# A change to a kernel

A Trainium2 kernel in raw Bass. Each change is traced through the code before it is run; then its result is given, and at the end why.

## The inputs

From the reference program:

~~~python
kernel_name = 'mk_pixart_resid_d1_seqx_r4_7f76ab'
~~~

The reference program's inputs, by name, type and shape:

~~~text
x: float32 [32, 128, 512]
ctx_2048: float32 [32, 128, 512]
itok_B_779_1933: int32 [32]
L0_ffn_router_w: float32 [512, 8]
L0_ffn_gate_up_w: float32 [8, 512, 512]
L0_ffn_down_w: float32 [8, 256, 512]
L0_ffn_shared_gate_w: float32 [512, 256]
L0_ffn_shared_up_w: float32 [512, 256]
L0_ffn_shared_down_w: float32 [256, 512]
~~~

## The kernel

This version passes the check below. Parts that the changes do not touch are left out, as marked.

~~~python
from contextlib import ExitStack
import numpy as np
import concourse.bass as bass
# ... lines 4 to 9 stand in the diff
ACT = mybir.ActivationFunctionType
AX = mybir.AxisListType
P = 128
B, ROWS, L = 32, 128, 512
H, DH = 8, 16
SETS, HS = 2, 4
KT = L // P
# ... lines 17 to 24 left out
STACK = len(Q_PART) * DH
SLOT = 32
LN_EPS = 1e-5
SCALE = 1.0 / (64 ** 0.5 * float(np.log(20)))
T = B * ROWS
D = L
E, F = 8, 256
TOP = 2
DC = D // P
FC = F // P
TILES = T * TOP // P + E - 1
def live(n, count=B):
    return 0 <= n < count if isinstance(n, int) else True
def run_steps(eng, step, first, lo, hi, last, ring=2):
    for b in range(first, lo):
        step(b, b % ring)
    with eng.Fori(0, (hi - lo) // ring) as i:
        b = eng.snap(i * ring + lo)
        for k in range(ring):
            step(b + k, (lo + k) % ring)
    for b in range(hi, last + 1):
        step(b, b % ring)
# ... lines 47 to 51 left out
def wait_apart(nc, dve, semaphore, value, mark, slot=1):
    dve.wait_ge(semaphore, value)
# ... lines 54 to 56 left out
def drain_ring(eng, sems, count, inc=16):
# ... lines 58 to 61 left out
def attention(nc, x, ctx_in, lengths, x2_dram, keep):
# ... lines 63 to 66 left out
    with ExitStack() as ctx:
        sb = lambda name, shape, dt: ctx.enter_context(nc.sbuf_tensor(name, shape, dt))
        ps = lambda name, shape, dt: ctx.enter_context(nc.psum_tensor(name, shape, dt))
        sem = lambda name: ctx.enter_context(nc.semaphore(name))
# ... lines 71 to 102 left out
        ident = keep["ident"]
# ... lines 104 to 106 left out
        turn_ps = ps("turn_ps", [P, L], F32)
# ... lines 108 to 147 left out
        def _(sp):
# ... lines 149 to 190 left out
            def load_parts(t, p):
# ... lines 192 to 196 left out
                sp.dma_start(rden_rows[:, p], at(rden_dram, t).rearrange("h (o f) -> h o f", o=1)
                             .broadcast_to([H, DH, L])).then_inc(parts_loaded[p], 16)
# ... lines 199 to 201 left out
            def clear_rows(t):
                if isinstance(t, int) and t == 0:
# ... lines 204 to 210 stand in the diff
                if live(b + 1):
                    load_stack(b + 1, 1 - p, 1)
# ... lines 213 to 233 left out
                for dst, src in loads.get(b, ()) if isinstance(b, int) else ():
                    sp.dma_start(dst, src).then_inc(keep["weights_loaded"], 16)
# ... lines 236 to 239 left out
        def _(pool):
            nc.gpsimd.memset(ident[:, :], 0.0).then_inc(consts, 1)
# ... lines 242 to 248 left out
            def split(t, p, src, slot, rest, hi_count, done):
# ... lines 250 to 252 left out
                nc.gpsimd.tensor_tensor(second, src[:, p], first, ALU.subtract).then_inc(split_steps, 1)
                if live(t - 1):
                    pool.wait_ge(done, t)
                nc.gpsimd.tensor_tensor(rest[:, :], src[:, p], first, ALU.subtract).then_inc(split_steps, 1)
                pool.wait_ge(split_steps, n + 2)
                nc.gpsimd.tensor_tensor(third, rest[:, :], second, ALU.subtract).then_inc(done, 1)
            def split_max(t, p, s):
                n = 2 * t + s
                value = neg_max[:, p, HS * KT * s:HS * KT * (s + 1)]
# ... lines 262 to 290 left out
        def _(dve):
# ... lines 292 to 297 left out
            nc.vector.tensor_scalar(len_scale[:, :], len_ln[:, :], SCALE, None, ALU.mult).then_inc(len_ready, 1)
# ... lines 299 to 314 left out
            def norm_scale(t, p):
                dve.wait_ge(rstd_ready, t + 1)
                col = len_scale[:, t:t + 1] if isinstance(t, int) else len_scale[:, bass.ds(t, 1)]
                nc.vector.tensor_tensor(q_scale[:, :], rstd[:, :], col, ALU.mult).then_inc(norm_steps, 1)
            def norm_apply(t, p):
# ... lines 320 to 322 left out
                nc.vector.tensor_scalar(q_norm[:, p], x_in[:, p], moments[:, 0:1], q_scale[:, :],
                                        ALU.subtract, ALU.mult).then_inc(q_normed, 1)
# ... lines 325 to 327 left out
            def invert(t, p):
# ... lines 329 to 331 left out
                nc.vector.reciprocal(rden[:, p], den[:, p]).then_inc(rden_ready, 1)
# ... lines 333 to 336 left out
            def max_first(t, p, s):
                if not (isinstance(t, int) and t == 0):
                    dve.wait_ge(nm_turned, 2 * t + s - 1)
                dve.wait_ge(max_done, PAIRS * t + PAIRS // 2 * (s + 1))
                nc.vector.tensor_copy(nm_split[:, s, 0], neg_max[:, p, HS * KT * s:HS * KT * (s + 1)])\
# ... lines 342 to 347 stand in the diff
                for i in range(PAIRS):
                    if live(b + 1):
                        row_max(b + 1, 1 - p, i)
                    if live(b + 1) and i % (PAIRS // 2) == PAIRS // 2 - 1:
# ... lines 352 to 360 stand in the diff
            nc.scalar.activation(len_ln[:, :], len_f[:, :], ACT.Ln).then_inc(len_ready, 1)
            def copy_v(t, p):
# ... lines 363 to 367 left out
                nc.scalar.activation(v_t[:, p, :, :, 0:DH], turn_ps[:, :].rearrange(
                    "k (t d h) -> k t h d", t=KT, h=H), ACT.Copy).then_inc(v_copied, 1)
# ... lines 370 to 381 left out
            def copy_o(t, p, s):
# ... lines 383 to 385 left out
                nc.scalar.activation(o_sb[:, p, s], o_ps[:, :], ACT.Copy).then_inc(o_copied, 1)
# ... lines 387 to 406 left out
        def _(pe):
# ... lines 408 to 412 left out
            def turn_v(t, p):
                turn_free(t, 2 * t)
                pe.wait_ge(ctx_loaded[p], landed(t, p))
                for k in range(KT):
                    last = nc.tensor.transpose(turn_ps[:, k * P:(k + 1) * P], ctx_sb[:, p, k * P:(k + 1) * P],
# ... lines 418 to 426 left out
            def scores_for_max(t, p, h, pair):
# ... lines 428 to 432 left out
                for c in range(2):
                    q0 = (2 * pair + c) * P
                    last = nc.tensor.matmul(smax_ps[:, i % 2, c], stack[0:STACK, p, 0, h, q0:q0 + P],
# ... lines 436 to 448 left out
            def attend(t, p, s, g, half):
# ... lines 450 to 457 left out
                for j in range(HS):
                    last = nc.tensor.matmul(o_ps[SLOT * j:SLOT * (j + 1), cols], v_t[:, p, g, HS * s + j, :],
# ... lines 460 to 462 left out
                if half == 1:
                    last.then_inc(pv_done, 1)
# ... lines 465 to 484 left out
                            turn_v(b + 1, 1 - p)
# ... lines 486 to 493 stand in the diff
        sem = lambda name: ctx.enter_context(nc.semaphore(name))
        x2_in = sb("r_x2_in", [P, RING, D], F32)
        xn = sb("r_xn", [P, 2, D], F32)
        xt = sb("r_xt", [P, 2, DC, P], F32)
# ... lines 498 to 502 left out
        rstd = sb("r_rstd", [P, 1], F32)
# ... lines 504 to 515 stand in the diff
        xt_copied = sem("r_xt_copied")
# ... lines 517 to 523 left out
        def _(sp):
            def step(t, p):
# ... lines 526 to 528 left out
                if isinstance(t, int) and 4 <= t < 4 + E:
                    sp.dma_start(keep["down"][:, t - 4], down_w[t - 4].rearrange("(c p) n -> p c n", p=P))\
                        .then_inc(down_loaded, 16)
            run_steps(sp, step, 0, 12, 32, 31, RING)
            sp.wait_ge(down_loaded, 16 * E)
# ... lines 534 to 547 stand in the diff
            def norm_moments(t):
                wait_apart(nc, dve, steps, 3 * t + 1, mark)
                nc.vector.bn_aggr(moments[:, :], stats[:, :]).then_inc(steps, 1)
            def norm_var(t):
                dve.wait_ge(steps, 3 * t + 2)
                nc.vector.tensor_scalar(var_eps[:, :], moments[:, 1:2], LN_EPS, None, ALU.add).then_inc(steps, 1)
            def norm_apply(t, p):
# ... lines 555 to 557 left out
                nc.vector.tensor_scalar(xn[:, p % 2], x2_in[:, p],
                                        moments[:, 0:1], rstd[:, :], ALU.subtract, ALU.mult).then_inc(normed, 1)
# ... lines 560 to 571 left out
            def step(b, p):
# ... lines 573 to 583 left out
                if old:
# ... lines 585 to 593 stand in the diff
                    act.wait_ge(logits_done, t - 1)
                nc.scalar.activation(xt[:, p], turn_ps[:, p].rearrange("k (c t) -> k c t", c=DC), ACT.Copy)\
                    .then_inc(xt_copied, 1)
            def keep_xn(t, p):
                nc.scalar.activation(keep["xn"][:, column(t), :], xn[:, p:p + 1], ACT.Copy).then_inc(xn_kept, 1)
            def copy_logits(t, p):
                act.wait_ge(logits_done, t + 1)
                if live(t - 2):
                    act.wait_ge(top_steps, 2 * (t - 1))
# ... lines 603 to 613 stand in the diff
                pe.wait_ge(normed, t + 1)
                if live(t - 2):
                    pe.wait_ge(xt_copied, t - 1)
                for c in range(DC):
                    last = nc.tensor.transpose(turn_ps[:, p, c * P:(c + 1) * P], xn[:, p, c * P:(c + 1) * P],
                                               keep["ident"][:, :])
                last.then_inc(turned, 1)
            def router(t, p):
                if isinstance(t, int) and t == 0:
                    pe.wait_ge(keep["weights_loaded"], keep["weights_count"])
                pe.wait_ge(xt_copied, t + 1)
                if live(t - 2):
                    pe.wait_ge(logits_copied, t - 1)
                for c in range(DC):
# ... lines 628 to 633 stand in the diff
                if live(b - 1):
                    router(b - 1, 1 - p)
            run_steps(pe, step, 0, 4, 32, 32)
EARLY = 18
PLAN_END = 5
class SharedExpert:
    def __init__(self, nc, ctx, name, tile_of, count, keep):
        sb = lambda part, shape: ctx.enter_context(nc.sbuf_tensor(f"{name}_{part}", shape, F32))
        ps = lambda part, shape: ctx.enter_context(nc.psum_tensor(f"{name}_{part}", shape, F32))
# ... lines 643 to 650 stand in the diff
        self.ht_ps = ps("ht_ps", [P, 2, 512])
        self.down_ps = ps("down_ps", [P, 2, D])
# ... lines 653 to 658 stand in the diff
        self.hid_turned = sem("hid_turned")
# ... lines 660 to 664 left out
    def scalar_step(self, act, j, p):
        if live(j, self.count):
            self.silu(act, j, p)
        if live(j + 1, self.count):
            self.copy_xt(act, j + 1)
        if live(j + 2, self.count):
            self.place_x(j + 2)
# ... lines 672 to 689 stand in the diff
        if live(j - 1):
# ... lines 691 to 700 stand in the diff
        if live(j + 1, self.count):
# ... lines 702 to 704 left out
        if live(j - 1, self.count):
            self.down(pe, j - 1, 1 - p)
        if live(j, self.count):
            self.turn_hidden(pe, j, p)
# ... lines 709 to 715 stand in the diff
        last.then_inc(self.turned, 1)
    def gate_up(self, pe, j, p):
# ... lines 718 to 726 stand in the diff
        if live(j - 2):
# ... lines 728 to 734 stand in the diff
        if live(j - 2):
            pe.wait_ge(self.acc_done, j - 1)
        for c in range(FC):
            last = self.nc.tensor.matmul(self.down_ps[:, p], self.hid_t[:, c], self.keep["shared_down"][:, c],
                                         start=(c == 0), stop=(c == FC - 1))
        last.then_inc(self.down_done, 1)
def dispatch(nc, x2_dram, acc_dram, keep):
# ... lines 742 to 744 left out
    xn = keep["xn"]
    rows_dram = keep["rows_dram"]
    with ExitStack() as ctx:
        sb = lambda name, shape, dt: ctx.enter_context(nc.sbuf_tensor(name, shape, dt))
        ps = lambda name, shape, dt: ctx.enter_context(nc.psum_tensor(name, shape, dt))
        sem = lambda name: ctx.enter_context(nc.semaphore(name))
# ... lines 751 to 756 left out
        ones = sb("p_ones", [P, P], BF16)
        before = sb("p_before", [P, P], BF16)
        chosen = sb("p_chosen", [P, TOP, B, E], BF16)
        either = sb("p_either", [P, B, E], BF16)
        count = sb("p_count", [P, B, E], F32)
        pos = sb("p_pos", [P, TOP, B], F32)
        over = sb("p_over", [P, E, MAXT], BF16)
        tiles = sb("p_tiles", [P, E], F32)
        ends = sb("p_ends", [P, 2, E], F32)
# ... lines 766 to 771 stand in the diff
        upto, place = (scaled[:, SLOTS - 1, k].rearrange("p (a b e) -> p a b e", a=2, b=B) for k in range(TOP))
# ... lines 773 to 779 left out
        row_scaled = sem("s_row_scaled")
        scattered = [sem(f"s_scattered{k}") for k in range(SLOTS)]
        tile_of = lambda j: j + EARLY - PLAN_END if isinstance(j, int) and j < PLAN_END else j - PLAN_END
        shared = SharedExpert(nc, ctx, "s", tile_of, EARLY, keep)
        block = ctx.enter_context(nc.Block())
        @block.sync
        def _(sp):
            def load(j, p):
                if isinstance(j, int) and RING <= j < RING + PLAN_END:
                    sp.wait_ge(acc_written, 16 * (j - RING + 1))
                elif live(j - RING):
                    sp.wait_ge(shared.acc_done, j - RING + 1)
                sp.dma_start(x2[:, p], at(x2_dram, tile_of(j))).then_inc(x2_loaded[p], 16)
            def write(j, p):
                sp.wait_ge(shared.acc_done, j + 1)
# ... lines 795 to 805 left out
        def _(pool):
            nc.gpsimd.iota(iota_e[:, :], pattern=[[1, E]], base=0, channel_multiplier=0).then_inc(iotas, 1)
            nc.gpsimd.iota(iota_k[:, :], pattern=[[P, MAXT]], base=0, channel_multiplier=0).then_inc(iotas, 1)
            nc.gpsimd.iota(iota_t[:, :], pattern=[[1, TILES]], base=0, channel_multiplier=0).then_inc(iotas, 1)
            nc.gpsimd.memset(ones[:, :], 1.0).then_inc(masks, 1)
# ... lines 811 to 814 left out
            for t in range(B):
                pool.wait_ge(row_scaled, TOP * (t + 1))
# ... lines 817 to 823 left out
        def _(dve):
            V = nc.vector
            done = [0]
            def then(instruction):
                done[0] += 1
                instruction.then_inc(chain, 1)
                dve.wait_ge(chain, done[0])
# ... lines 831 to 867 left out
            def plan_places(now):
                then(V.tensor_tensor(place[:, 0], upto[:, now], count[:, :, :], ALU.subtract))
                then(V.tensor_tensor(place[:, 1], place[:, 0], starts[:, :, :].broadcast_to([P, B, E]), ALU.add))
                then(V.tensor_tensor(place[:, 0], place[:, 1], plan_ps[:, 0].rearrange("p (b e) -> p b e", b=B),
                                     ALU.add))
            def plan_pick(k):
                then(V.tensor_tensor(upto[:, k], chosen[:, k], place[:, 0], ALU.mult))
                then(V.tensor_reduce(pos[:, k], upto[:, k], AX.X, ALU.add))
                then(V.tensor_copy(keep["place"][:, :, k], pos[:, k]))
            def plan_owners(cur):
# ... lines 878 to 884 stand in the diff
                    dve.wait_ge(prob_done, 1)
                if not (isinstance(n, int) and n == 0):
                    dve.wait_ge(scattered[slot], 16 * TOP * n)
# ... lines 888 to 894 stand in the diff
                if isinstance(j, int) and j < PLAN_END:
                    total = x2[:, p:p + 1]
                else:
                    dve.wait_ge(row_scaled, TOP * (j - PLAN_END + 1))
                    total = xn[:, column(tile_of(j)), :]
# ... lines 900 to 907 stand in the diff
                step(b, p)
# ... lines 909 to 914 stand in the diff
            now = plan_running_counts()
# ... lines 916 to 920 left out
            for k in range(TOP):
# ... lines 922 to 927 stand in the diff
            nc.scalar.activation(keep["prob"][:, :, :], keep["top_val"][:, :, :], ACT.Sigmoid).then_inc(prob_done, 1)
            shared.scalar_start()
            run_steps(act, lambda j, p: shared.scalar_step(act, j, p), -1, 3, EARLY - 3, EARLY - 1)
        @block.tensor
        def _(pe):
            def rank():
# ... lines 934 to 937 left out
                nc.tensor.matmul(plan_ps[:, 1], ones[:, :], flags, start=True, stop=True).then_inc(ranked, 1)
# ... lines 939 to 941 left out
def experts(nc, y_dram, keep):
    RING = 4
    rows = keep["rows_dram"].rearrange("(i p) d -> i p d", p=P)
    N = TILES
    with ExitStack() as ctx:
        sb = lambda name, shape, dt: ctx.enter_context(nc.sbuf_tensor(name, shape, dt))
# ... lines 948 to 954 stand in the diff
        y = sb("e_y", [P, 2, D], F32)
        turn_ps = ps("e_turn_ps", [P, D], F32)
        gu_ps = ps("e_gu_ps", [P, 2, 2 * F], F32)
        ht_ps = ps("e_ht_ps", [P, 2, 512], F32)
        down_ps = ps("e_down_ps", [P, 2, D], F32)
# ... lines 960 to 965 stand in the diff
        hid_turned = sem("e_hid_turned")
        hid_copied = sem("e_hid_copied")
        down_done = sem("e_down_done")
        y_done = sem("e_y_done")
# ... lines 970 to 972 left out
        def _(sp):
            def step(i, p):
# ... lines 975 to 978 left out
                if live(i, N):
                    sp.wait_ge(y_done, i + 1)
                    sp.dma_start(at(y_dram, i), y[:, p % 2]).then_inc(y_written[p % 2], 16)
            run_steps(sp, step, -3, 4, N - 3, N - 1, RING)
            drain_ring(sp, y_written, N)
        @block.vector
        def _(dve):
            def hidden(t, p):
                dve.wait_ge(gated, t + 1)
# ... lines 988 to 993 stand in the diff
                    dve.wait_ge(down_done, t - 1)
                nc.vector.tensor_copy(hid_t[:, p], ht_ps[:, p, 0:F].rearrange("k (c t) -> k c t", c=FC))\
                    .then_inc(hid_copied, 1)
            def copy_y(t, p):
# ... lines 998 to 1030 stand in the diff
            def owner(t):
                return pe.value_load(keep["owner"][0:1, column(t)], min_val=0, max_val=E - 1)
# ... lines 1033 to 1039 stand in the diff
                last.then_inc(turned, 1)
            def gate_up(t, p):
                e = owner(t)
# ... lines 1043 to 1052 stand in the diff
                if live(t - 2, N):
                    pe.wait_ge(hid_copied, t - 1)
                for c in range(FC):
                    last = nc.tensor.transpose(ht_ps[:, p, c * P:(c + 1) * P], hid[:, p, c * P:(c + 1) * P],
                                               keep["ident"][:, :])
                last.then_inc(hid_turned, 1)
            def down(t, p):
                e = owner(t)
                pe.wait_ge(hid_copied, t + 1)
                if live(t - 2, N):
                    pe.wait_ge(y_done, t - 1)
                for c in range(FC):
                    last = nc.tensor.matmul(down_ps[:, p], hid_t[:, p, c],
                                            keep["down_flat"][:, bass.ds(e * (FC * D) + c * D, D)],
                                            start=(c == 0), stop=(c == FC - 1))
                last.then_inc(down_done, 1)
# ... lines 1069 to 1078 left out
def combine(nc, x2_dram, acc_dram, y_dram, out, keep):
    RING = 4
    Y_RING = 2 * RING
    LATE = B - EARLY
    total = keep["xn"]
    y_rows = y_dram.rearrange("i p d -> (i p) d")
    with ExitStack() as ctx:
        sb = lambda name, shape, dt: ctx.enter_context(nc.sbuf_tensor(name, shape, dt))
        sem = lambda name: ctx.enter_context(nc.semaphore(name))
# ... lines 1088 to 1095 left out
        shared = SharedExpert(nc, ctx, "c", lambda j: j + EARLY, LATE, keep)
        block = ctx.enter_context(nc.Block())
        @block.sync
        def _(sp):
            def load(j, p):
                if live(j - RING):
                    sp.wait_ge(shared.acc_done, j - RING + 1)
                sp.dma_start(x2[:, p], at(x2_dram, EARLY + j)).then_inc(x2_loaded[p], 16)
            def write(t):
                sp.wait_ge(out_done, t + 1)
                sp.dma_start(at(out, t), total[:, column(t), :]).then_inc(out_written, 16)
# ... lines 1107 to 1127 left out
        def _(dve):
            def accumulate(j, p):
                dve.wait_ge(shared.down_done, j + 1)
                dve.wait_ge(x2_loaded[p], landed(j, p, 16, RING))
                nc.vector.tensor_tensor(total[:, column(EARLY + j), :], x2[:, p:p + 1],
                                        shared.down_ps[:, p % 2:p % 2 + 1], ALU.add).then_inc(shared.acc_done, 1)
            def finish(t, p, late):
                dve.wait_ge(gathered[p], landed(t, p, 32, Y_RING))
                nc.vector.tensor_tensor(y[:, p, 0], y[:, p, 0], y[:, p, 1], ALU.add).then_inc(summed, 1)
                if late:
                    dve.wait_ge(shared.acc_done, t - EARLY + 1)
                dve.wait_ge(summed, t + 1)
# ... lines 1140 to 1152 stand in the diff
        @block.scalar
        def _(act):
            shared.scalar_start()
            run_steps(act, lambda j, p: shared.scalar_step(act, j, p), -1, 3, LATE - 3, LATE - 1)
# ... lines 1157 to 1159 left out
def program(nc, x, ctx_2048, itok_B_779_1933, router_w, gate_up_w, down_w, shared_gate_w, shared_up_w,
            shared_down_w, out):
    scr = lambda name, shape: nc.dram_tensor(name, shape, F32, kind="Internal").ap()
    x2_dram = scr("x2_dram", [B, P, D])
    acc_dram = scr("acc_dram", [PLAN_END, P, D])
# ... lines 1165 to 1188 stand in the diff
        attention(nc, x, ctx_2048, itok_B_779_1933, x2_dram, keep)
        keep["top_val"] = sb("top_val_all", [P, B, TOP], F32)
        keep["top_idx"] = sb("top_idx_all", [P, B, TOP], F32)
# ... lines 1192 to 1197 stand in the diff
            keep["down"] = down_flat[:, :].rearrange("p (e c n) -> p e c n", e=E, c=FC)
            route(nc, x2_dram, down_w, keep)
# ... lines 1200 to 1223 left out
~~~

## The check

Each version is built for the chip and then run in the instruction-level simulator with its race detector on. The run must end, and the outputs must be finite and agree with the reference within bounds. A version can fail by a data race, a semaphore race, a deadlock, NaN or inf, wrong values, a read of memory that it has not written, or a refusal by the build. The simulator fills memory that was never written with NaN and refuses most reads of bytes that still belong to an earlier tile.

## Change 1, to the kernel above

~~~diff
--- before.py
+++ after.py
@@ -4,6 +4,7 @@
 from concourse import mybir
 F32 = mybir.dt.float32
 BF16 = mybir.dt.bfloat16
+F16 = mybir.dt.float16
 I32 = mybir.dt.int32
 U32 = mybir.dt.uint32
 ALU = mybir.AluOpType
@@ -204,7 +205,7 @@
                     sp.wait_ge(consts, 6)
                 sp.dma_start(at(keep["rows_dram"].rearrange("(b r) d -> b r d", b=B), t), zeros[:, :])\
                     .then_inc(zeros_written, 16)
-            loads = {b: [] for b in (0, 1, 2, 3, 4, 29, 30, 31, 32)}
+            loads = {b: [] for b in (0, 1, 2, 3)}
             for n, load_of in enumerate(keep["weight_loads"]):
                 loads[list(loads)[n % len(loads)]].append(load_of)
             def step(b, p):
@@ -342,6 +343,11 @@
                     .then_inc(nm_first, 1)
             between = {0: (k_first, norm_stats), 1: (norm_moments, norm_var), 3: (norm_scale, norm_apply),
                        4: (q_first,)}
+            def weight_max(c):
+                dve.wait_ge(keep["weights_loaded"], keep["weights_count"])
+                chunk = chunk_32(keep["gate_up"], c)
+                nc.vector.tensor_reduce(keep["chunk_max"][:, column(c)], chunk, AX.X, ALU.max,
+                                        apply_absolute_value=True)
             def step(b, p):
                 if isinstance(b, int) and b == -1:
                     nc.vector.memset(stack[STACK:STACK + PARTS, :, 1, :, :], 1.0).then_inc(shift_ones, 1)
@@ -352,9 +358,16 @@
                         max_first(b + 1, 1 - p, i // (PAIRS // 2))
                     for part in between.get(i, ()) if live(b + 2) else ():
                         part(b + 2, p)
+                    if i == 9 and (not isinstance(b, int) or FIRST_MAX <= b < B):
+                        weight_max(b)
+                    if i > 9 and isinstance(b, int) and B - 3 <= b < B:
+                        n = 6 * (b - B + 3) + i - 10
+                        if n < FIRST_MAX + CHUNKS - B:
+                            weight_max(n if n < FIRST_MAX else B + n - FIRST_MAX)
                     if i == 12 and live(b - 1):
                         invert(b - 1, 1 - p)
-            run_steps(dve, step, -2, 3, 29, 32)
+            FIRST_MAX = 5
+            run_steps(dve, step, -2, FIRST_MAX, 29, 32)
         @block.scalar
         def _(act):
             act.wait_ge(len_ready, 1)
@@ -486,8 +499,21 @@
             run_steps(pe, step, -1, 1, 31, 32)
 def column(t):
     return slice(t, t + 1) if isinstance(t, int) else bass.ds(t, 1)
+EXPERTS = E + 1
+CHUNKS = EXPERTS * DC
+X_SCALE = 512.0
+W_TOP = 8192.0
+SCALE_STEPS = 17
+WHOLE = ((0, 0), (0, 1), (1, 0))
+def chunk_32(w, c):
+    return w[:, c * 2 * F:(c + 1) * 2 * F] if isinstance(c, int) else w[:, bass.ds(c * 2 * F, 2 * F)]
+def chunk_16(w, c, part):
+    at_ = c * 4 * F + part * 2 * F
+    return w[:, at_:at_ + 2 * F] if isinstance(c, int) else w[:, bass.ds(at_, 2 * F)]
 def route(nc, x2_dram, down_w, keep):
     RING = 4
+    w32 = keep["gate_up"]
+    w16 = keep["gate_up_16"]
     with ExitStack() as ctx:
         sb = lambda name, shape, dt: ctx.enter_context(nc.sbuf_tensor(name, shape, dt))
         ps = lambda name, shape, dt: ctx.enter_context(nc.psum_tensor(name, shape, dt))
@@ -504,12 +530,28 @@
         logits = sb("r_logits", [P, 2, E], F32)
         top_val = sb("r_top_val", [P, 2, 8], F32)
         top_idx = sb("r_top_idx", [P, 2, 8], U32)
+        ones = sb("r_ones", [P, P], F32)
+        col_max = sb("r_col_max", [P, EXPERTS], F32)
+        top_w = sb("r_top_w", [EXPERTS, 1], F32)
+        pow_tmp = sb("r_pow_tmp", [EXPERTS, 3], F32)
+        powers = sb("r_powers", [EXPERTS, 2], F32)
+        diagonal = sb("r_diagonal", [EXPERTS, 2, EXPERTS], F32)
+        chunk_scale = sb("r_chunk_scale", [P, EXPERTS, DC], F32)
+        staged = sb("r_staged", [P, 2, 2 * F], F32)
+        pause = sb("r_pause", [1, 4], F32)
+        scale_ps = ps("r_scale_ps", [P, 512], F32)
         turn_ps = ps("r_turn_ps", [P, 2, D], F32)
         logit_ps = ps("r_logit_ps", [P, 2, 512], F32)
         x2_loaded = [sem(f"x2_loaded{k}") for k in range(RING)]
         down_loaded = sem("down_loaded")
         steps = sem("r_norm_steps")
         power_ready = sem("r_power_ready")
+        pause_ready = sem("r_pause_ready")
+        scale_steps = sem("r_scale_steps")
+        scale_turned = sem("r_scale_turned")
+        staged_ready = sem("r_staged_ready")
+        high_ready = sem("r_high_ready")
+        low_ready = sem("r_low_ready")
         rstd_ready = sem("r_rstd_ready")
         normed = sem("r_normed")
         turned = sem("r_turned")
@@ -534,14 +576,53 @@
         @block.gpsimd
         def _(pool):
             nc.gpsimd.memset(power[:, :], -0.5).then_inc(power_ready, 1)
+            nc.gpsimd.memset(ones[:, :], 1.0).then_inc(power_ready, 1)
             pool.wait_ge(power_ready, 1)
+            def low_part(c, p):
+                pool.wait_ge(high_ready, c + 1)
+                nc.gpsimd.tensor_tensor(chunk_16(w16, c, 1), staged[:, p], chunk_16(w16, c, 0), ALU.subtract)\
+                    .then_inc(low_ready, 1)
             def step(t, p):
                 pool.wait_ge(steps, 3 * t + 3)
                 nc.gpsimd.tensor_tensor(rstd[:, :], var_eps[:, :], power[:, :], ALU.pow).then_inc(rstd_ready, 1)
-            run_steps(pool, step, 0, 0, 32, 31)
+                if live(t - 1):
+                    low_part(t - 1, 1 - p)
+            run_steps(pool, step, 0, 2, 32, 31)
+            for c in range(B - 1, CHUNKS):
+                low_part(c, c % 2)
         @block.vector
         def _(dve):
             nc.vector.memset(mark[:, :], 0.0)
+            nc.vector.memset(pause[:, :], 0.0).then_inc(pause_ready, 1)
+            done = [0]
+            def then(instruction):
+                done[0] += 1
+                instruction.then_inc(scale_steps, 1)
+                dve.wait_ge(scale_steps, done[0])
+            def power_of_two(out, value, tmp):
+                then(nc.vector.tensor_scalar(tmp[:, 0:1], value, float(2 ** 23 + 1), None, ALU.mult))
+                then(nc.vector.tensor_tensor(tmp[:, 1:2], tmp[:, 0:1], value, ALU.subtract))
+                then(nc.vector.tensor_tensor(out, tmp[:, 0:1], tmp[:, 1:2], ALU.subtract))
+            def scales():
+                V = nc.vector
+                then(V.tensor_reduce(col_max[:, :], keep["chunk_max"][:, :].rearrange("p (e c) -> p e c", c=DC),
+                                     AX.X, ALU.max))
+                dve.wait_ge(scale_turned, 1)
+                then(V.tensor_reduce(top_w[:, :], scale_ps[0:EXPERTS, 0:P], AX.X, ALU.max))
+                then(V.tensor_scalar(top_w[:, :], top_w[:, :], 1e-30, None, ALU.max))
+                then(V.reciprocal(powers[:, 1:2], top_w[:, :]))
+                power_of_two(powers[:, 0:1], powers[:, 1:2], pow_tmp)
+                then(V.reciprocal(pow_tmp[:, 2:3], powers[:, 0:1]))
+                power_of_two(powers[:, 1:2], pow_tmp[:, 2:3], pow_tmp)
+                then(V.tensor_scalar(powers[:, 0:1], powers[:, 0:1], W_TOP, None, ALU.mult))
+                then(V.tensor_scalar(powers[:, 1:2], powers[:, 1:2], 1.0 / (W_TOP * X_SCALE), None, ALU.mult))
+                for k in range(2):
+                    then(V.tensor_scalar(diagonal[:, k], keep["ident"][0:EXPERTS, 0:EXPERTS], powers[:, k:k + 1],
+                                         None, ALU.mult))
+                dve.wait_ge(scale_turned, 2)
+                then(V.tensor_copy(chunk_scale[:, :, :], scale_ps[:, 0:EXPERTS].rearrange("p (e o) -> p e o", o=1)
+                                   .broadcast_to([P, EXPERTS, DC])))
+                then(V.tensor_copy(keep["unscale"][:, :], scale_ps[:, EXPERTS:2 * EXPERTS]))
             def norm_stats(t, p):
                 dve.wait_ge(x2_loaded[p], landed(t, p, 16, RING))
                 nc.vector.bn_stats(stats[:, :], x2_in[:, p]).then_inc(steps, 1)
@@ -585,9 +666,21 @@
                     keep_top(b - 2, p % 2)
                 if new:
                     norm_apply(b + 1, (p + 1) % RING)
+            scales()
             run_steps(dve, step, -1, 3, 31, 33, RING)
         @block.scalar
         def _(act):
+            def scaled_chunk(c, p):
+                if live(c - 2, CHUNKS):
+                    act.wait_ge(low_ready, c - 1)
+                    nc.scalar.activation(pause[:, 1:2], pause[:, 0:1], ACT.Copy)
+                e_scale = chunk_scale[:, :, :].rearrange("p e c -> p (e c)")[:, column(c)]
+                nc.scalar.activation(staged[:, p], chunk_32(w32, c), ACT.Identity, scale=e_scale)\
+                    .then_inc(staged_ready, 1)
+            def high_part(c, p):
+                act.wait_ge(staged_ready, c + 1)
+                nc.scalar.activation(pause[:, 2:3], pause[:, 0:1], ACT.Copy)
+                nc.scalar.activation(chunk_16(w16, c, 0), staged[:, p], ACT.Copy).then_inc(high_ready, 1)
             def copy_xt(t, p):
                 act.wait_ge(turned, t + 1)
                 if live(t - 2):
@@ -603,11 +696,19 @@
                 nc.scalar.activation(logits[:, p], logit_ps[:, p, 0:E], ACT.Copy).then_inc(logits_copied, 1)
             def step(b, p):
                 if live(b):
+                    scaled_chunk(b, p)
                     copy_xt(b, p)
                     keep_xn(b, p)
                 if live(b - 1):
                     copy_logits(b - 1, 1 - p)
+                if live(b):
+                    high_part(b, p)
+            act.wait_ge(pause_ready, 1)
+            act.wait_ge(scale_steps, SCALE_STEPS)
             run_steps(act, step, 0, 4, 32, 32)
+            for c in range(B, CHUNKS):
+                scaled_chunk(c, c % 2)
+                high_part(c, c % 2)
         @block.tensor
         def _(pe):
             def turn(t, p):
@@ -628,6 +729,13 @@
                     last = nc.tensor.matmul(logit_ps[:, p, 0:E], xt[:, p, c], keep["router"][:, c],
                                             start=(c == 0), stop=(c == DC - 1))
                 last.then_inc(logits_done, 1)
+            pe.wait_ge(scale_steps, 1)
+            nc.tensor.transpose(scale_ps[0:EXPERTS, 0:P], col_max[:, :], keep["ident"][:, :]).then_inc(scale_turned, 1)
+            pe.wait_ge(scale_steps, SCALE_STEPS - 2)
+            pe.wait_ge(power_ready, 2)
+            nc.tensor.matmul(scale_ps[:, 0:2 * EXPERTS], ones[0:EXPERTS, :],
+                             diagonal[:, :, :].rearrange("q k e -> q (k e)"), start=True, stop=True)\
+                .then_inc(scale_turned, 1)
             def step(b, p):
                 if live(b):
                     turn(b, p)
@@ -643,8 +751,9 @@
         sem = lambda part: ctx.enter_context(nc.semaphore(f"{name}_{part}"))
         self.nc, self.tile_of, self.count, self.keep = nc, tile_of, count, keep
         self.x = sb("x", [P, 1, D])
-        self.xt = sb("xt", [P, DC, P])
-        self.hid = sb("hid", [P, 2, F])
+        self.xt = ctx.enter_context(nc.sbuf_tensor(f"{name}_xt", [P, 2, DC, P], F16))
+        self.hid = sb("hid", [P, F])
+        self.up = sb("up", [P, F])
         self.hid_t = sb("hid_t", [P, FC, P])
         self.turn_ps = ps("turn_ps", [P, D])
         self.gu_ps = ps("gu_ps", [P, 2, 2 * F])
@@ -653,6 +762,8 @@
         self.x_placed = sem("x_placed")
         self.turned = sem("turned")
         self.xt_copied = sem("xt_copied")
+        self.xt_low = sem("xt_low")
+        self.up_done = sem("up_done")
         self.gu_done = sem("gu_done")
         self.gated = sem("gated")
         self.hid_done = sem("hid_done")
@@ -672,18 +783,19 @@
         if live(j, self.count):
             self.copy_hidden(act, j, p)
     def place_x(self, j):
-        self.nc.scalar.activation(self.x[:, :, :], self.keep["xn"][:, column(self.tile_of(j)), :], ACT.Copy)\
-            .then_inc(self.x_placed, 1)
+        self.nc.scalar.activation(self.x[:, :, :], self.keep["xn"][:, column(self.tile_of(j)), :], ACT.Copy,
+                                  scale=X_SCALE).then_inc(self.x_placed, 1)
     def silu(self, act, j, p):
         act.wait_ge(self.gu_done, j + 1)
-        if live(j - 2):
-            act.wait_ge(self.hid_turned, j - 1)
-        self.nc.scalar.activation(self.hid[:, p], self.gu_ps[:, p, 0:F], ACT.Silu).then_inc(self.gated, 1)
+        if live(j - 1):
+            act.wait_ge(self.hid_turned, j)
+        self.nc.scalar.activation(self.hid[:, :], self.gu_ps[:, p, 0:F], ACT.Silu,
+                                  scale=self.keep["unscale"][:, E:E + 1]).then_inc(self.gated, 1)
     def copy_xt(self, act, j):
         act.wait_ge(self.turned, j + 1)
         if live(j - 1):
             act.wait_ge(self.gu_done, j)
-        self.nc.scalar.activation(self.xt[:, :, :], self.turn_ps[:, :].rearrange("k (c t) -> k c t", c=DC),
+        self.nc.scalar.activation(self.xt[:, 0], self.turn_ps[:, :].rearrange("k (c t) -> k c t", c=DC),
                                   ACT.Copy).then_inc(self.xt_copied, 1)
     def copy_hidden(self, act, j, p):
         act.wait_ge(self.hid_turned, j + 1)
@@ -691,10 +803,26 @@
             act.wait_ge(self.down_done, j)
         self.nc.scalar.activation(self.hid_t[:, :, :], self.ht_ps[:, p, 0:F].rearrange("k (c t) -> k c t", c=FC),
                                   ACT.Copy).then_inc(self.hid_copied, 1)
+    def low_xt(self, dve, j):
+        dve.wait_ge(self.xt_copied, j + 1)
+        if live(j - 1):
+            dve.wait_ge(self.gu_done, j)
+        self.nc.vector.tensor_tensor(self.xt[:, 1], self.turn_ps[:, :].rearrange("k (c t) -> k c t", c=DC),
+                                     self.xt[:, 0], ALU.subtract).then_inc(self.xt_low, 1)
     def hidden(self, dve, j, p):
         dve.wait_ge(self.gated, j + 1)
-        self.nc.vector.tensor_tensor(self.hid[:, p], self.hid[:, p], self.gu_ps[:, p, F:], ALU.mult)\
+        if live(j - 1):
+            dve.wait_ge(self.hid_done, j)
+        self.nc.vector.tensor_scalar(self.up[:, :], self.gu_ps[:, p, F:], self.keep["unscale"][:, E:E + 1], None,
+                                     ALU.mult).then_inc(self.up_done, 1)
+        dve.wait_ge(self.up_done, j + 1)
+        self.nc.vector.tensor_tensor(self.hid[:, :], self.hid[:, :], self.up[:, :], ALU.mult)\
             .then_inc(self.hid_done, 1)
+    def vector_step(self, dve, j, p):
+        if live(j, self.count):
+            self.hidden(dve, j, p)
+        if live(j + 1, self.count):
+            self.low_xt(dve, j + 1)
     def tensor_step(self, pe, j, p, between=None):
         if live(j, self.count):
             self.gate_up(pe, j, p)
@@ -709,7 +837,7 @@
     def turn(self, pe, j):
         pe.wait_ge(self.x_placed, j + 1)
         if live(j - 1):
-            pe.wait_ge(self.xt_copied, j)
+            pe.wait_ge(self.xt_low, j)
         for c in range(DC):
             last = self.nc.tensor.transpose(self.turn_ps[:, c * P:(c + 1) * P], self.x[:, 0, c * P:(c + 1) * P],
                                             self.keep["ident"][:, :])
@@ -718,9 +846,13 @@
         pe.wait_ge(self.xt_copied, j + 1)
         if live(j - 2):
             pe.wait_ge(self.hid_done, j - 1)
-        for c in range(DC):
-            last = self.nc.tensor.matmul(self.gu_ps[:, p], self.xt[:, c], self.keep["shared_gu"][:, c],
-                                         start=(c == 0), stop=(c == DC - 1))
+        for x_part, w_part in WHOLE:
+            if x_part == 1:
+                pe.wait_ge(self.xt_low, j + 1)
+            for c in range(DC):
+                last = self.nc.tensor.matmul(self.gu_ps[:, p], self.xt[:, x_part, c],
+                                             chunk_16(self.keep["gate_up_16"], E * DC + c, w_part),
+                                             start=(x_part + w_part + c == 0), stop=(x_part == 1 and c == DC - 1))
         last.then_inc(self.gu_done, 1)
     def turn_hidden(self, pe, j, p):
         pe.wait_ge(self.hid_done, j + 1)
@@ -728,7 +860,7 @@
             pe.wait_ge(self.hid_copied, j - 1)
         for c in range(FC):
             last = self.nc.tensor.transpose(self.ht_ps[:, p, c * P:(c + 1) * P],
-                                            self.hid[:, p, c * P:(c + 1) * P], self.keep["ident"][:, :])
+                                            self.hid[:, c * P:(c + 1) * P], self.keep["ident"][:, :])
         last.then_inc(self.hid_turned, 1)
     def down(self, pe, j, p):
         pe.wait_ge(self.hid_copied, j + 1)
@@ -766,6 +898,7 @@
         starts = sb("p_starts", [P, 1, E], F32)
         passed = sb("p_passed", [P, TILES, E], BF16)
         owner = sb("p_owner", [P, TILES], F32)
+        tile_tmp = sb("p_tile_tmp", [P, TILES], F32)
         plan_ps = ps("p_plan_ps", [P, 2, B * E], F32)
         x2 = sb("s_x2", [P, RING, D], F32)
         scaled = sb("s_scaled", [P, SLOTS, TOP, D], F32)
@@ -878,7 +1011,16 @@
                 then(V.tensor_tensor(passed[:, :, :], num_t[:, :, :].broadcast_to([P, TILES, E]),
                                      ends[:, cur:cur + 1, :].broadcast_to([P, TILES, E]), ALU.is_ge))
                 then(V.tensor_reduce(owner[:, :], passed[:, :, :], AX.X, ALU.add))
-                then(V.tensor_scalar(keep["owner"][:, :], owner[:, :], float(E - 1), None, ALU.min))
+                then(V.tensor_scalar(owner[:, :], owner[:, :], float(E - 1), None, ALU.min))
+                then(V.tensor_copy(keep["owner"][:, :], owner[:, :]))
+            def plan_unscale():
+                for e in range(E):
+                    into = keep["tile_unscale"] if e == 0 else tile_tmp
+                    then(V.tensor_scalar(into[:, :], owner[:, :], float(e), keep["unscale"][:, e:e + 1],
+                                         ALU.is_equal, ALU.mult))
+                    if e > 0:
+                        then(V.tensor_tensor(keep["tile_unscale"][:, :], keep["tile_unscale"][:, :], tile_tmp[:, :],
+                                             ALU.add))
             def scale(n, slot):
                 t = n * SLOTS + slot
                 if isinstance(t, int) and t == 0:
@@ -888,7 +1030,7 @@
                 for k in range(TOP):
                     prob = keep["prob"][:, column(t), k:k + 1].rearrange("p o k -> p (o k)")
                     V.tensor_scalar(scaled[:, slot, k], xn[:, column(t), :].rearrange("p o d -> p (o d)"), prob,
-                                    None, ALU.mult).then_inc(row_scaled, 1)
+                                    X_SCALE, ALU.mult, ALU.mult).then_inc(row_scaled, 1)
             def accumulate(j, p):
                 dve.wait_ge(shared.down_done, j + 1)
                 dve.wait_ge(x2_loaded[p], landed(j, p, 16, RING))
@@ -900,8 +1042,7 @@
                 V.tensor_tensor(total, x2[:, p:p + 1], shared.down_ps[:, p % 2:p % 2 + 1], ALU.add)\
                     .then_inc(shared.acc_done, 1)
             def step(b, p):
-                if live(b, EARLY):
-                    shared.hidden(dve, b, p % 2)
+                shared.vector_step(dve, b, p % 2)
                 if live(b - 1):
                     accumulate(b - 1, (p - 1) % RING)
             def step_and_scale(b, p):
@@ -909,6 +1050,7 @@
                 for slot in range(SLOTS):
                     if live((b - PLAN_END) * SLOTS + slot):
                         scale(b - PLAN_END, slot)
+            shared.low_xt(dve, 0)
             step(0, 0)
             plan_choices()
             step(1, 1)
@@ -922,6 +1064,7 @@
                 plan_pick(k)
             step(4, 0)
             plan_owners(cur)
+            plan_unscale()
             run_steps(dve, step_and_scale, PLAN_END, PLAN_END + 2, PLAN_END + 10, EARLY, RING)
         @block.scalar
         def _(act):
@@ -948,7 +1091,8 @@
         ps = lambda name, shape, dt: ctx.enter_context(nc.psum_tensor(name, shape, dt))
         sem = lambda name: ctx.enter_context(nc.semaphore(name))
         x = sb("e_x", [P, RING, D], F32)
-        xt = sb("e_xt", [P, 2, DC, P], F32)
+        xt = sb("e_xt", [P, 2, DC, P], F16)
+        pause = sb("e_pause", [1, 4], F32)
         gate = sb("e_gate", [P, 2, F], F32)
         hid = sb("e_hid", [P, 2, F], F32)
         hid_t = sb("e_hid_t", [P, 2, FC, P], F32)
@@ -960,6 +1104,8 @@
         x_loaded = [sem(f"e_x_loaded{k}") for k in range(RING)]
         turned = sem("e_turned")
         xt_copied = sem("e_xt_copied")
+        xt_low = sem("e_xt_low")
+        pause_ready = sem("e_pause_ready")
         gu_done = sem("e_gu_done")
         gated = sem("e_gated")
         hid_done = sem("e_hid_done")
@@ -988,6 +1134,12 @@
                 if live(t - 2, N):
                     dve.wait_ge(hid_turned, t - 1)
                 nc.vector.tensor_tensor(hid[:, p], gate[:, p], gu_ps[:, p, F:], ALU.mult).then_inc(hid_done, 1)
+            def low_xt(t):
+                dve.wait_ge(xt_copied, t + 1)
+                if live(t - 1, N):
+                    dve.wait_ge(gu_done, t)
+                nc.vector.tensor_tensor(xt[:, 1], turn_ps[:, :].rearrange("k (c t) -> k c t", c=DC), xt[:, 0],
+                                        ALU.subtract).then_inc(xt_low, 1)
             def copy_hidden(t, p):
                 dve.wait_ge(hid_turned, t + 1)
                 if live(t - 2, N):
@@ -998,33 +1150,40 @@
                 dve.wait_ge(down_done, t + 1)
                 if live(t - 2, N):
                     dve.wait_ge(y_written[p], landed(t - 2, p))
-                nc.vector.tensor_copy(y[:, p], down_ps[:, p]).then_inc(y_done, 1)
+                nc.vector.tensor_scalar(y[:, p], down_ps[:, p], keep["tile_unscale"][:, column(t)], None,
+                                        ALU.mult).then_inc(y_done, 1)
             def step(i, p):
                 if live(i, N):
                     hidden(i, p)
+                if live(i + 1, N):
+                    low_xt(i + 1)
                 if live(i - 1, N):
                     copy_y(i - 1, 1 - p)
                 if live(i, N):
                     copy_hidden(i, p)
-            run_steps(dve, step, 0, 4, N - 1, N)
+            nc.vector.memset(pause[:, :], 0.0).then_inc(pause_ready, 1)
+            run_steps(dve, step, -1, 4, N - 1, N)
         @block.scalar
         def _(act):
             def copy_xt(t, p):
                 act.wait_ge(turned, t + 1)
-                if live(t - 2, N):
-                    act.wait_ge(gu_done, t - 1)
-                nc.scalar.activation(xt[:, p], turn_ps[:, :].rearrange("k (c t) -> k c t", c=DC), ACT.Copy)\
+                if live(t - 1, N):
+                    act.wait_ge(gu_done, t)
+                nc.scalar.activation(xt[:, 0], turn_ps[:, :].rearrange("k (c t) -> k c t", c=DC), ACT.Copy)\
                     .then_inc(xt_copied, 1)
             def silu(t, p):
                 act.wait_ge(gu_done, t + 1)
                 if live(t - 2, N):
                     act.wait_ge(hid_done, t - 1)
-                nc.scalar.activation(gate[:, p], gu_ps[:, p, 0:F], ACT.Silu).then_inc(gated, 1)
+                nc.scalar.activation(pause[:, 1:2], pause[:, 0:1], ACT.Copy)
+                nc.scalar.activation(gate[:, p], gu_ps[:, p, 0:F], ACT.Silu,
+                                     scale=keep["tile_unscale"][:, column(t)]).then_inc(gated, 1)
             def step(i, p):
                 if live(i, N):
                     silu(i, p)
                 if live(i + 1, N):
                     copy_xt(i + 1, 1 - p)
+            act.wait_ge(pause_ready, 1)
             run_steps(act, step, -1, 3, N - 2, N - 1)
         @block.tensor
         def _(pe):
@@ -1033,7 +1192,7 @@
             def turn(t, p):
                 pe.wait_ge(x_loaded[p], landed(t, p, 16, RING))
                 if live(t - 1, N):
-                    pe.wait_ge(xt_copied, t)
+                    pe.wait_ge(xt_low, t)
                 for c in range(DC):
                     last = nc.tensor.transpose(turn_ps[:, c * P:(c + 1) * P], x[:, p, c * P:(c + 1) * P],
                                                keep["ident"][:, :])
@@ -1043,10 +1202,15 @@
                 pe.wait_ge(xt_copied, t + 1)
                 if live(t - 2, N):
                     pe.wait_ge(hid_done, t - 1)
-                for c in range(DC):
-                    last = nc.tensor.matmul(gu_ps[:, p], xt[:, p, c],
-                                            keep["gate_up"][:, bass.ds(e * (DC * 2 * F) + c * 2 * F, 2 * F)],
-                                            start=(c == 0), stop=(c == DC - 1))
+                for x_part, w_part in WHOLE:
+                    if x_part == 1:
+                        pe.wait_ge(xt_low, t + 1)
+                    for c in range(DC):
+                        at_ = e * (DC * 4 * F) + (c * 4 * F + w_part * 2 * F)
+                        last = nc.tensor.matmul(gu_ps[:, p], xt[:, x_part, c],
+                                                keep["gate_up_16"][:, bass.ds(at_, 2 * F)],
+                                                start=(x_part + w_part + c == 0),
+                                                stop=(x_part == 1 and c == DC - 1))
                 last.then_inc(gu_done, 1)
             def turn_hidden(t, p):
                 pe.wait_ge(hid_done, t + 1)
@@ -1140,13 +1304,13 @@
                 nc.vector.tensor_tensor(total[:, column(t), :], total[:, column(t), :], y[:, p:p + 1, 0], ALU.add)\
                     .then_inc(out_done, 1)
             def step(j, p, late):
-                if live(j, LATE):
-                    shared.hidden(dve, j, p % 2)
+                shared.vector_step(dve, j, p % 2)
                 if live(j - 1, LATE):
                     accumulate(j - 1, (p - 1) % RING)
                 for k in range(2):
                     finish(2 * j + k, 2 * p + k, late)
             dve.wait_ge(acc_loaded, 16)
+            shared.low_xt(dve, 0)
             run_steps(dve, lambda j, p: step(j, p, False), 0, 1, EARLY // 2, EARLY // 2 - 1, RING)
             run_steps(dve, lambda j, p: step(j, p, True), EARLY // 2, EARLY // 2, LATE - 1, B // 2 - 1,
                       RING)
@@ -1165,24 +1329,24 @@
     y_dram = scr("y_dram", [TILES, P, D])
     with ExitStack() as ctx:
         sb = lambda name, shape, dt: ctx.enter_context(nc.sbuf_tensor(name, shape, dt))
-        gate_up = sb("gate_up", [P, E * DC * 2 * F], F32)
-        shared_gu = sb("shared_gu", [P, DC, 2 * F], F32)
+        gate_up = sb("gate_up", [P, CHUNKS * 2 * F], F32)
         shared_down = sb("shared_down", [P, FC, D], F32)
         router = sb("router", [P, DC, E], F32)
         keep = {
             "rows_dram": scr("rows_dram", [TILES * P, D]),
             "ident": sb("ident", [P, P], F32),
             "router": router,
-            "shared_gu": shared_gu,
             "shared_down": shared_down,
             "gate_up": gate_up,
+            "gate_up_16": gate_up[:, :].bitcast(F16),
+            "chunk_max": sb("chunk_max", [P, CHUNKS], F32),
             "weights_loaded": ctx.enter_context(nc.semaphore("weights_loaded")),
         }
-        gu_e = gate_up[:, :].rearrange("p (e c n) -> p e c n", e=E, c=DC)
+        gu_e = gate_up[:, :].rearrange("p (e c n) -> p e c n", e=EXPERTS, c=DC)
         keep["weight_loads"] = [(gu_e[:, e], gate_up_w[e].rearrange("(c p) n -> p c n", p=P)) for e in range(E)]
         keep["weight_loads"] += [
-            (shared_gu[:, :, 0:F], shared_gate_w.rearrange("(c p) n -> p c n", p=P)),
-            (shared_gu[:, :, F:], shared_up_w.rearrange("(c p) n -> p c n", p=P)),
+            (gu_e[:, E, :, 0:F], shared_gate_w.rearrange("(c p) n -> p c n", p=P)),
+            (gu_e[:, E, :, F:], shared_up_w.rearrange("(c p) n -> p c n", p=P)),
             (shared_down[:, :, :], shared_down_w.rearrange("(c p) n -> p c n", p=P)),
             (router[:, :, :], router_w.rearrange("(c p) n -> p c n", p=P))]
         keep["weights_count"] = 16 * len(keep["weight_loads"])
@@ -1192,6 +1356,8 @@
         keep["prob"] = sb("prob_all", [P, B, TOP], F32)
         keep["place"] = sb("place_all", [P, B, TOP], U32)
         keep["owner"] = sb("owner_all", [P, TILES], I32)
+        keep["unscale"] = sb("unscale", [P, EXPERTS], F32)
+        keep["tile_unscale"] = sb("tile_unscale", [P, TILES], F32)
         keep["xn"] = sb("xn_all", [P, B, D], F32)
         with nc.sbuf_tensor("down", [P, E * FC * D], F32) as down_flat:
             keep["down_flat"] = down_flat
~~~

### Trace

1. Hunks in order.
- Adds `F16`.
- Attention SP: the `loads` keys shrink to 0..3, so all weight DMAs on `weights_loaded` are issued early.
- Attention DVE: new `weight_max(c)` reads `gate_up` and writes `keep["chunk_max"]`; the loop start moves from 3 to `FIRST_MAX` = 5.
- Constants `EXPERTS` = 9, `CHUNKS` = 36, `SCALE_STEPS` = 17; helpers `chunk_32`, `chunk_16`; `w16` is an F16 view of `gate_up`.
- Route: new SBUF tiles, PSUM `scale_ps`, six semaphores.
- Route Pool: `ones` memset increments `power_ready` a second time; new `low_part`.
- Route DVE: `pause`, `then`, `power_of_two`, `scales()`.
- Route ACT: `scaled_chunk`, `high_part`.
- Route PE: one transpose and one matmul into `scale_ps`.
- `SharedExpert`: `xt` F16 with two parts, `hid` single-buffered, `up`, `low_xt`, three-product `gate_up`.
- Dispatch: `tile_tmp`, `plan_unscale`, rows scaled by `X_SCALE`, `low_xt(dve, 0)`.
- Experts: F16 `xt`, `low_xt`, scaled `silu` and `copy_y`.
- Combine: `vector_step`.
- Program: `shared_gu` folded into `gate_up`; new `chunk_max`, `unscale`, `tile_unscale`.

2. Are all 36 `chunk_max` columns written? `i == 9` covers b = 5..28 (loop) and 29..31. For b = 29: n = 0..5, with limit 5 + 36 − 32 = 9, giving c = 0..4, then 32 + 5 − 5 = 32. For b = 30: n = 6, 7, 8 give 33, 34, 35. For b = 31: n ≥ 12, none. All 36 are covered if `PAIRS` = 16. The definition of `PAIRS` is left out. The loop runs (29 − 5) // 2 = 12 trips.

3. Do the weights land first? `weight_max` begins with `dve.wait_ge(keep["weights_loaded"], keep["weights_count"])`. Twelve loads, three per step, at b = 0..3; the count is 192, the full total. SP's own `run_steps` bounds are left out, but keys 0..4 were integer steps before. The first DVE wait is at b = 5, after SP has issued them.

4. `weight_max` carries no `then_inc`. Its reader is the first `tensor_reduce` of `scales()` in the next block, on the same engine. Between them stand later DVE instructions and the block end. The block-end synchronisation is not printed.

5. `scale_steps` count. Increments: `col_max` 1, `top_w` 2, 3, reciprocal 4, `power_of_two` 5–7, reciprocal 8, second `power_of_two` 9–11, two scalings 12–13, `diagonal` 14–15, `chunk_scale` 16, `unscale` 17. PE waits for 1 before the transpose and 15 before the matmul; ACT waits for 17. These match. The matmul overwrites `scale_ps` after DVE's read at step 2 has completed, and DVE reads again after `scale_turned` ≥ 2. `then` waits after every increment, so each value has one producer. Printed route PSUM: 1 + 2 + 2 = 5 banks of 8.

6. `power_ready`. The lines are:
`nc.gpsimd.memset(power[:, :], -0.5).then_inc(power_ready, 1)`
`nc.gpsimd.memset(ones[:, :], 1.0).then_inc(power_ready, 1)`
`pool.wait_ge(power_ready, 1)`.
Before the change one increment existed and the wait at 1 named it. Now two increments are issued with no wait between them, and the wait stays at 1 while the total is 2. Can the `ones` increment meet it? The Trainium skill, "GPSIMD Engine Reference", states that completion gates only what waits on the instruction's semaphore, and that each Q7 core starts the next instruction as soon as its share of the previous one is done. An instruction completes when all eight cores are done, and each core takes the two memsets in sequence. So the last core finishes the `power` share before its `ones` share. Both increments come from one engine queue, and value 1 follows the `power` memset. In addition, the `pow` reads `power` on the partitions of the core that wrote them. PE waits for 2, the total. The suspicion weakens to a residual risk of a semaphore report.

7. In-place split of `gate_up`. Chunk c in F32 spans 2F × 4 = 2048 bytes; `chunk_16(c, 0)` and `chunk_16(c, 1)` cover its two 1024-byte halves. `scaled_chunk` reads the chunk and increments `staged_ready`; `high_part` waits for `staged_ready` ≥ c + 1 before writing half 0; Pool waits for `high_ready` ≥ c + 1 before writing half 1 and reading `staged[:, p]`. Reuse of `staged[:, p]` at c waits for `low_ready` ≥ c − 1, meaning chunk c − 2 is finished. Pool slot: `low_part(t - 1, 1 - p)` gives (t − 1) % 2. The tail covers c = 31..35.

8. Deadlock in route? ACT step b needs `low_part(b − 2)`, in Pool step b − 1, which needs `steps` ≥ 3b from DVE's `norm_var(b − 1)` and `high_part(b − 2)` from an earlier ACT step. DVE normalises tile b + 1 in step b, ahead of ACT. Pool's `pow` for tile t + 1 sits behind `low_part(t − 1)`, needing ACT step t − 1, which needs tile t − 1 turned and `logits` of t − 2; all are earlier tiles. No cycle forms. At b = 32 ACT only copies logits.

9. `SharedExpert` with a single `hid`. `silu(j)` waits for `hid_turned` ≥ j; PE issues `turn_hidden(j − 1)` before `gate_up(j)`. `hidden` waits for `gated`, then for `hid_done` ≥ j before overwriting `up`, then `up_done`. `copy_xt(j)` and `low_xt(j)` wait for `gu_done` ≥ j; `low_xt` reads `turn_ps` after `xt_copied`, and `turn(j)` waits for `xt_low` ≥ j. `gate_up(j)` waits for `xt_low` ≥ j + 1, produced in DVE step j − 1 after `hidden(j − 1)`. `place_x(j + 2)` overwrites `x` after `copy_xt(j + 1)` waited for `turned` ≥ j + 2. `low_xt(dve, 0)` is called before step 0 in both blocks. Scaling: x × 512 against w × s, undone by `unscale` = 1/(s × 512) on both gate and up.

10. Values. `power_of_two` computes c = v(2²³ + 1), then c − (c − v), a rounding of v to one bit. Scaled weights stay under about 1.5 × 8192, within F16. Normalised x of 512 elements is at most √511 ≈ 22.6; × 512 gives 11,600, under 65,504. In experts, `hid` = silu(gate × u) × raw up, and `copy_y` multiplies by `tile_unscale` once, which removes the remaining factor since `down` is linear. `plan_unscale` adds exactly one match per tile after `owner` is clamped to 7.

11. Experts loops. N = 64 + 7 = 71. DVE starts at −1, which runs only `low_xt(0)`; the loop covers 4..69, with `low_xt(70)` last; steps 70 and 71 follow. `live` returns True for loop indices, and t = 5..70 are all valid. `turn(t)` waits for `xt_low` ≥ t; the PE step order is left out. `silu` and `copy_y` read `tile_unscale`, written in the earlier dispatch block.

12. Space. `gate_up` grows by 8 KiB and `shared_gu` (8 KiB) goes. Route adds about 5 KiB (`staged` 4096, `ones` 512, small tiles). `SharedExpert`: `xt` stays 2 KiB, `hid` + `up` stays 2 KiB. The total cannot be formed, since many allocations are left out.

13. Weighing. No certain fault appears: counts match, slots line up, scaling cancels. The residual risks are the wait at 1 on `power_ready` and the unsignalled `chunk_max` writes. The riskiest new access is the in-place overwrite of `gate_up` through `w16`, closed by `act.wait_ge(staged_ready, c + 1)` and `pool.wait_ge(high_ready, c + 1)`. The forecast is a pass.

Verdict before the run: it passes the check (chance of passing: 62 in 100).

### Result

The version passed the check.

## Why change 1 passed

A near version failed with a data race:

~~~text
PsumBankConflict: PSUM bank conflict (core 0): Activation READ(s_gu_ps) and the earlier DVE READ(s_gu_ps) both use PSUM bank 2, partitions 0-31, and nothing orders them: the earlier instruction is DVE instruction #1278 and engine Activation is only synchronized with DVE instructions through #1277.
[cut]
~~~

From that version to this one:

~~~diff
--- before.py
+++ after.py
@@ -811,10 +811,9 @@
                                      self.xt[:, 0], ALU.subtract).then_inc(self.xt_low, 1)
     def hidden(self, dve, j, p):
-        dve.wait_ge(self.gu_done, j + 1)
+        dve.wait_ge(self.gated, j + 1)
         if live(j - 1):
             dve.wait_ge(self.hid_done, j)
         self.nc.vector.tensor_scalar(self.up[:, :], self.gu_ps[:, p, F:], self.keep["unscale"][:, E:E + 1], None,
                                      ALU.mult).then_inc(self.up_done, 1)
-        dve.wait_ge(self.gated, j + 1)
         dve.wait_ge(self.up_done, j + 1)
         self.nc.vector.tensor_tensor(self.hid[:, :], self.hid[:, :], self.up[:, :], ALU.mult)\
~~~

The tightest place is `gu_ps` in `SharedExpert`. With F = 256, `gu_ps[:, p]` holds 512 fp32 values, 2 KiB, exactly one bank. The change moves DVE's read of its upper half from the old `tensor_tensor` into `tensor_scalar(self.up[:, :], self.gu_ps[:, p, F:], ...)`, while ACT's `silu` reads the lower half, `self.gu_ps[:, p, 0:F]`.

The rule comes from the Trainium skill, "PSUM — Partial Sum Buffer": two engines on one bank and quadrant at once collide, reads against reads and disjoint columns included. The message agrees.

In this version `hidden` opens with `dve.wait_ge(self.gated, j + 1)`. `gated` is incremented by the `silu` activation itself, so ACT's read has completed before DVE's begins. That wait stood first in `hidden` before the change too.

The near version opened with `dve.wait_ge(self.gu_done, j + 1)` and moved the `gated` wait below the `up` read. Both engines were then released by the same `gu_done` count, with nothing between them. The message reports ACT and DVE reads of `s_gu_ps` in bank 2, partitions 0-31, with ACT synchronized through DVE #1277 but not #1278. The pair is likely `silu` and the `up` read of one tile.

The simulator pass settles nothing about the chip; a chip run is not run.

The trace in hindsight. Step 9 decided it: "`hidden` waits for `gated`" is the line that keeps the two reads of one bank apart. The step never named the shared bank of `gu_ps`, and step 13 ranked the in-place split of `gate_up` as riskiest instead.

Steps 2, 3, 4, 11 and 12 rested on left-out lines: `PAIRS`, SP's loop bounds, the block end, the PE step order and the allocations. Step 9's order of `turn_hidden` and `gate_up` is printed and holds.

The pass settles SBUF space and, for the simulator only, the wait at 1 on `power_ready`, the unsignalled `chunk_max` writes, and their coverage.

To carry over. When a change adds or moves a VectorE or ScalarE read of a PSUM tile, check which other engine reads the same bank, even in other columns. Confirm that one read is ordered after the other's completion, directly or through another engine's waits; being released by the same matmul count is not enough.
